# A change to a kernel

A Trainium2 kernel in raw Bass. Each change is traced through the code before it is run; then its result is given, and at the end why.

## The inputs

From the reference program:

~~~python
kernel_name = 'mk_sandwich_d1_jaxref_r8_d1d55c'
~~~

The reference program's inputs, by name, type and shape:

~~~text
L0_attn_x: float32 [4, 1024, 128]
L0_attn_W_dq: float32 [128, 32]
L0_attn_W_uq: float32 [32, 128]
L0_attn_W_dkv: float32 [128, 32]
L0_attn_W_uk: float32 [32, 128]
L0_attn_W_uv: float32 [32, 128]
L0_attn_W_o: float32 [128, 128]
L0_ffn_wqkv: float32 [2, 128, 1536]
L0_ffn_q_scale: float32 [2, 64]
L0_ffn_k_scale: float32 [2, 64]
L0_ffn_wo: float32 [2, 512, 128]
L0_ffn_ln_g: float32 [2, 128]
L0_ffn_ln_b: float32 [2, 128]
L0_ffn_w1: float32 [2, 128, 682]
L0_ffn_b1: float32 [2, 682]
L0_ffn_w2: float32 [2, 341, 128]
L0_ffn_b2: float32 [2, 128]
~~~

## The kernel

This version passes the check below. Parts that the changes do not touch are left out, as marked.

~~~python
from contextlib import ExitStack
import numpy as np
import concourse.bass as bass
from concourse import mybir
F32 = mybir.dt.float32
BF16 = mybir.dt.bfloat16
ALU = mybir.AluOpType
ACT = mybir.ActivationFunctionType
AX = mybir.AxisListType
B, S, D = 4, 1024, 128
P = 128
NT = B * S // P
TB = S // P
NCH = NT // 4
NH, DK, DC = 16, 8, 32
HG = 4
NG = NH // HG
# ... lines 18 to 20 left out
NM = 3 * HG
# ... lines 22 to 26 left out
DEPTH, HEADS, DH, WIN = 2, 8, 64, 64
# ... lines 28 to 33 left out
def ge(eng, sem, count):
    if isinstance(count, int) and count <= 0:
# ... lines 36 to 40 left out
def load_group(sp, io, sb, b, g):
    into = sb["stack_in"][g]
    q_src = io["q_parts"][b, g].rearrange("a d j n -> (a d) (j n)").unsqueeze(1).broadcast_to((3 * DK, 3, HG * S))
    k_src = io["k_parts"][b, g].rearrange("d r j n -> (d r) (j n)").unsqueeze(0).broadcast_to((3, 3 * DK, HG * S))
# ... lines 45 to 47 left out
    sp.dma_start(sb["vs"][g][:, 0:TB * HG * VA], sb["v_all"][:, g, bass.ts(b, TB), :].rearrange("p t a -> p (t a)")).then_inc(into, 16)
def project(nc, io, sb):
    with ExitStack() as ctx:
        def tile(name, shape, dt=F32):
            return ctx.enter_context(nc.sbuf_tensor(name, shape, dt))
        def sem(name):
            return ctx.enter_context(nc.semaphore(name))
# ... lines 55 to 81 left out
        def _(sp):
# ... lines 83 to 85 left out
            sp.dma_start(sb["x"][:, 8:NT, :], x_v[:, 8:NT, :]).then_inc(x_in[2], 16)
# ... lines 87 to 108 left out
        def _(act):
# ... lines 110 to 125 left out
            def copy_v(c, par):
                act.wait_ge(v_done, c + 1)
                if isinstance(c, int) and c == 0:
                    act.wait_ge(ones_set, 3)
                for g in range(NG):
                    src = psV[:, :].rearrange("p (t g j d) -> p g t j d", t=4, g=NG, j=HG)[:, g]
# ... lines 132 to 136 left out
            pipelined(act, NCH, 2, [(2, copy_xnT), (1, normal), (3, copy_v)])
        @block.gpsimd
        def _(pool):
# ... lines 140 to 148 left out
            pipelined(pool, NCH, 2, [(0, powers)])
        @block.vector
        def _(dve):
            dve.memset(sb["v_all"][:, :, :, :], 1.0).then_inc(ones_set, 1)
            def mean(c, par):
                if isinstance(c, int) and c < 3:
                    dve.wait_ge(x_in[c], 16)
                for t in range(4):
                    i = dve.bn_stats(stats[:, par, t, :], sb["x"][:, c * 4 + t, :])
                i.then_inc(stats_done, 1)
                dve.wait_ge(stats_done, c + 1)
                at_least(dve, shift_done, 0, c, -1)
                at_least(dve, rstd_done, 0, c, -1)
                carry_wait(dve, sb)
                for t in range(4):
                    i = dve.bn_aggr(mv[:, par, t, :], stats[:, par, t, :])
                i.then_inc(mean_done, 1)
            def shifts(c, par):
                dve.wait_ge(rstd_done, c + 1)
                at_least(dve, xn_done, 0, c, -1)
                dve.scalar_tensor_tensor(out=shift[:, par, :], in0=mv[:, par, :, 0], scalar=-1.0, in1=rstd[:, par, :],
                                         op0=ALU.mult, op1=ALU.mult).then_inc(shift_done, 1)
            def cut(c, par, w):
                if w == 0 and (not isinstance(c, int) or c >= 2):
                    dve.wait_ge(parts_out[par], (c - par) * (8 * 6))
                dve.wait_ge(qk_done, 2 * c + w + 1)
                dve.tensor_copy(parts[:, par, w, 0, :], psQK[:, w, :]).then_inc(hi_done, 1)
                dve.wait_ge(hi_done, 2 * c + w + 1)
                dve.tensor_tensor(rem[:, par, w, :], psQK[:, w, :], parts[:, par, w, 0, :], ALU.subtract).then_inc(rem1_done, 1)
                dve.wait_ge(rem1_done, 2 * c + w + 1)
                dve.tensor_copy(parts[:, par, w, 1, :], rem[:, par, w, :]).then_inc(mid_done, 1)
                dve.wait_ge(mid_done, 2 * c + w + 1)
                dve.tensor_tensor(parts[:, par, w, 2, :], rem[:, par, w, :], parts[:, par, w, 1, :], ALU.subtract).then_inc(parts_done, 1)
            def copy_weights():
                dve.wait_ge(w_done, 1)
                for w in range(2):
                    dve.tensor_copy(w_heads[:, w, :].rearrange("p (g d j) -> p g d j", g=NG, j=HG),
                                    psQK[:, w, 0:D].rearrange("p (g j d) -> p g d j", g=NG, j=HG)).then_inc(w_copied, 1)
                dve.tensor_copy(w_heads[:, 2, :], psQK[:, 1, D:2 * D]).then_inc(w_copied, 1)
            def cut_q(c, par):
                if isinstance(c, int) and c == 0:
                    copy_weights()
                cut(c, par, 0)
            def cut_k(c, par):
                cut(c, par, 1)
            pipelined(dve, NCH, 2, [(3, cut_q), (1, shifts), (0, mean), (3, cut_k)])
        @block.tensor
        def _(pe):
            pe.wait_ge(w_in, 16 * 6)
            pe.transpose(psC[0:2 * DC, 0:P], sb["w_down"], sb["ident"]).then_inc(down_turned, 1)
            pe.wait_ge(down_copied, 1)
            pe.matmul(psQK[:, 0, 0:D], w_downT[0:DC, :], sb["w_uq"][0:DC, :], start=True, stop=True)
            pe.matmul(psQK[:, 1, 0:2 * D], w_downT[DC:2 * DC, :], sb["w_ukv"][DC:2 * DC, :], start=True, stop=True).then_inc(w_done, 1)
            def transposes(c, par):
                at_least(pe, xn_done, 0, c, 1)
                at_least(pe, xnT_copied, 0, c, -1)
                for t in range(4):
                    i = pe.transpose(psT[:, par, t * P:(t + 1) * P], xn[:, par, t, :], sb["ident"])
                i.then_inc(xnT_done, 1)
            def heads(c, par):
                if isinstance(c, int) and c == 0:
                    pe.wait_ge(w_copied, 3)
                at_least(pe, xnT_copied, 0, c, 1)
                for w in range(2):
                    if not isinstance(c, int) or c > 0:
                        pe.wait_ge(rem1_done, 2 * c + w - 1)
                    pe.matmul(psQK[:, w, :], w_heads[:, w, :], xnT[:, par, :], start=True, stop=True).then_inc(qk_done, 1)
                if not isinstance(c, int) or c > 0:
                    pe.wait_ge(v_copied, c)
                for t in range(4):
                    i = pe.matmul(psV[:, t * P:(t + 1) * P], xnT[:, par, t * P:(t + 1) * P], w_heads[:, 2, :], start=True, stop=True)
                i.then_inc(v_done, 1)
            pipelined(pe, NCH, 2, [(2, transposes), (3, heads)])
MAX_UNITS = [(i, j, kc) for i in range(TB) for j in range(HG) for kc in range(i // 4 + 1)]
EXP_GROUPS = [(qc, kt) for qc in range(2) for kt in range(4 * qc + 4)]
NMU, NEG_ = len(MAX_UNITS), len(EXP_GROUPS)
NEU = NEG_ * HG
NM_A = sum(1 for i, _, _ in MAX_UNITS if i < 4)
assert NMU == NEU
def attend(nc, io, sb):
    with ExitStack() as ctx:
        def tile(name, shape, dt=F32):
            return ctx.enter_context(nc.sbuf_tensor(name, shape, dt))
        def sem(name):
            return ctx.enter_context(nc.semaphore(name))
# ... lines 234 to 240 stand in the diff
        nmT = tile("a_nmT", [NM, S], BF16)
        rec = tile("a_rec", [P, 2, 4, HG])
        spare = tile("a_spare", [P, 6])
        psM = ctx.enter_context(nc.psum_tensor("a_psM", [P, 3, 512], F32))
        psE = ctx.enter_context(nc.psum_tensor("a_psE", [P, 3, 512], F32))
        psO = ctx.enter_context(nc.psum_tensor("a_psO", [P, 2, 512], F32))
        psOb = psO[:, :, :].bitcast(BF16)
        nm_in = [sem("nm_in_a"), sem("nm_in_b")]
        max_ready, max_read = sem("max_ready"), sem("max_read")
        score_ready, exp_done, av_done = sem("score_ready"), sem("exp_done"), sem("av_done")
        nm_step, nm_parts, nm_T, nm_copied = sem("nm_step"), sem("nm_parts"), sem("nm_T"), sem("nm_copied")
        o_copied, o_T, rec_done, o_read = sem("o_copied"), sem("o_T"), sem("rec_done"), sem("o_read")
        pad_set = sem("pad_set")
        C_MAX, C_EXP, C_AV, C_O, C_T, C_R = 3, 3, 3, 2, 2, 2
        block = ctx.enter_context(nc.Block())
        NSTAGE = B * NG
        @block.sync
        def _(sp):
            def send_maxima(s, g, half):
                sp.wait_ge(nm_copied, 2 * s + half + 1)
                cols = slice(512 * half, 512 * half + 512)
                sp.dma_start(qs[ROWS:ROWS + NM, g, :, cols], nmT[:, cols].unsqueeze(1).broadcast_to((NM, HG, 512))).then_inc(nm_in[half], 16)
            for g in range(1, NG):
                load_group(sp, io, sb, 0, g)
            for par in range(2):
                sp.wait_ge(sb["parts_out"][par], 16 * 6 * (NCH // 2))
            send_maxima(0, 0, 0)
            with sp.Fori(0, B - 1) as b:
                for g in range(NG):
                    e = b * NG + g
                    send_maxima(e, g, 1)
                    send_maxima(e + 1, (g + 1) % NG, 0)
                    sp.wait_ge(av_done, e * NEG_ + NEG_ + C_AV)
                    load_group(sp, io, sb, b + 1, g)
            for g in range(NG):
                e = (B - 1) * NG + g
                send_maxima(e, g, 1)
                if g < NG - 1:
                    send_maxima(e + 1, g + 1, 0)
            for half in range(2):
                sp.wait_ge(nm_in[half], 16 * NSTAGE)
        @block.gpsimd
        def _(pool):
            for g in range(NG):
                pool.memset(vs[g][:, TB * HG * VA:], 0.0).then_inc(pad_set, 1)
        @block.tensor
        def _(pe):
            pe.wait_ge(sb["const_in"], 64)
            pe.wait_ge(pad_set, NG)
            def max_unit(s, g, u):
                i, j, kc = MAX_UNITS[u]
                n = min(512, (i + 1) * P - 512 * kc)
                out = psM[:, u % 3, 0:n]
                diag = kc == i // 4
                pe.wait_ge(max_read, s * NMU + (u + 1))
                mm = pe.matmul(out, qs[:, g, j, i * P:(i + 1) * P], ks[:, g, j, 512 * kc:512 * kc + n],
                               start=True, stop=not diag)
                if diag:
                    mm = pe.matmul(out[:, n - P:n], sb["ident_b"], sb["mask_q"], start=False, stop=True)
                mm.then_inc(max_ready, 1)
            def score(e, g, n, j):
                qc, kt = EXP_GROUPS[n]
                q0 = max(512 * qc, kt * P)
                w = 512 * (qc + 1) - q0
                diag = kt * P >= 512 * qc
                u = n * HG + j
                pe.wait_ge(exp_done, e * NEU + (u + 1))
                out = psE[:, u % 3, 0:w]
                mm = pe.matmul(out, ks[:, g, j, kt * P:(kt + 1) * P], qs[:, g, j, q0:q0 + w], start=True, stop=not diag)
                if diag:
                    mm = pe.matmul(out[:, 0:P], sb["ident_b"], sb["mask_k"], start=False, stop=True)
                mm.then_inc(score_ready, 1)
            def values(e, g, n):
                qc, kt = EXP_GROUPS[n]
                q0 = max(0, kt * P - 512 * qc)
                pe.wait_ge(exp_done, e * NEU + (n + 1) * HG + C_EXP)
                if kt == 0:
                    pe.wait_ge(o_read, e * 2 + qc + 1)
                    if isinstance(e, int) and e == 0:
                        pe.wait_ge(nm_copied, qc + 1)
                for j in range(HG):
                    mm = pe.matmul(psO[32 * j:32 * j + 32, qc, q0:512],
                                   vs[g][:, kt * HG * VA + j * VA:kt * HG * VA + j * VA + 32],
# ... lines 324 to 326 left out
            def turn_maxima(s, half):
                pe.wait_ge(nm_parts, 2 * s + half + 1)
                pe.wait_ge(o_copied, 2 * s - 1 + half + C_O)
                for t in range(4):
                    i = 4 * half + t
                    mm = pe.transpose(psOb[0:NM, half, t * P:(t + 1) * P], nmp[:, i, :, :].rearrange("p j a -> p (j a)"), sb["ident_b"])
# ... lines 333 to 340 left out
            def slot(e, g, first, more):
# ... lines 342 to 344 left out
                for n in range(NEG_):
                    if n == 0:
                        pe.wait_ge(nm_in[0], 16 * e + 16)
                    if n == 4:
                        pe.wait_ge(nm_in[1], 16 * e + 16)
                    for j in range(HG):
                        score(e, g, n, j)
                        if more:
                            max_unit(e + 1, g1, n * HG + j)
                    if n:
                        values(e, g, n - 1)
                    elif not first:
                        values(e - 1, (g - 1) % NG, NEG_ - 1)
                    if n == 1:
                        turn_maxima(e, 1)
                    if n == 3 and not first:
                        turn_outputs(e - 1, 1, True)
                    if n == 5 and more:
                        turn_maxima(e + 1, 0)
                    if n == 7:
                        turn_outputs(e, 0, more)
            pe.wait_ge(sb["stack_in"][0], 16 * GROUP_LOADS)
            for u in range(NMU):
                max_unit(0, 0, u)
                if u == NM_A + 6:
                    turn_maxima(0, 0)
            slot(0, 0, True, True)
            with pe.Fori(0, B - 1) as b:
                for k in range(1, NG + 1):
                    slot(b * NG + k, k % NG, False, True)
            for g in range(1, NG):
                slot((B - 1) * NG + g, g, False, g < NG - 1)
            values(NSTAGE - 1, NG - 1, NEG_ - 1)
            turn_outputs(NSTAGE - 1, 1, False)
        @block.scalar
        def _(act):
            def exps(e, n):
                qc, kt = EXP_GROUPS[n]
                w = 512 * (qc + 1) - max(512 * qc, kt * P)
                act.wait_ge(av_done, e * NEG_ + (n + 1))
                for j in range(HG):
                    u = n * HG + j
                    act.wait_ge(score_ready, e * NEU + (u + 1))
                    act.activation(prob[n % 3][:, j, 0:w], psE[:, u % 3, 0:w], ACT.Exp, scale=SCALE0).then_inc(exp_done, 1)
            def copy_maxima(s, half):
                act.wait_ge(nm_T, 2 * s + half + 1)
                if not isinstance(s, int) or s > 0:
                    act.wait_ge(nm_in[half], 16 * s)
                cols = slice(512 * half, 512 * half + 512)
                act.activation(nmT[:, cols], psOb[0:NM, half, 0:512], ACT.Copy).then_inc(nm_copied, 1)
            def copy_outputs(e, qc):
                act.wait_ge(av_done, e * NEG_ + (4 if qc == 0 else NEG_) + C_AV)
                act.wait_ge(o_T, 2 * e + qc - 1 + C_T)
                act.activation(oT[:, qc, :], psO[:, qc, :], ACT.Copy).then_inc(o_copied, 1)
            def slot(e, first, more):
                for n in range(NEG_):
                    exps(e, n)
                    if n == 0 and not first:
                        copy_outputs(e - 1, 1)
                    if n == 1:
                        copy_maxima(e, 1)
                    if n == 4:
                        copy_outputs(e, 0)
                    if n == 6 and more:
                        copy_maxima(e + 1, 0)
            copy_maxima(0, 0)
            slot(0, True, True)
            with act.Fori(0, B - 1) as b:
                for k in range(1, NG + 1):
                    slot(b * NG + k, False, True)
            for g in range(1, NG):
                slot((B - 1) * NG + g, False, g < NG - 1)
            copy_outputs(NSTAGE - 1, 1)
        @block.vector
        def _(dve):
            dve.memset(spare[:, 0:1], 0.0).then_inc(max_read, C_MAX)
            dve.memset(spare[:, 1:2], 0.0).then_inc(exp_done, C_EXP)
            dve.memset(spare[:, 2:3], 0.0).then_inc(av_done, C_AV)
            dve.memset(spare[:, 3:4], 0.0).then_inc(o_copied, C_O)
            dve.memset(spare[:, 4:5], 0.0).then_inc(o_T, C_T)
            dve.memset(spare[:, 5:6], 0.0).then_inc(o_read, C_R)
            def maximum(s, u):
# ... lines 427 to 433 stand in the diff
                part = [nmp[:, tiles, :, a].rearrange("p i j -> p (i j)") for a in range(3)]
# ... lines 435 to 441 stand in the diff
                    ge(dve, nm_T, 2 * s + half - 1)
                    dve.tensor_copy(part[0], nm[:, half, :]).then_inc(nm_step, 1)
                if k == 2:
                    dve.tensor_tensor(nmr[:, half, :], nm[:, half, :], part[0], ALU.subtract).then_inc(nm_step, 1)
                if k == 3:
                    dve.tensor_copy(part[1], nmr[:, half, :]).then_inc(nm_step, 1)
                if k == 4:
                    dve.tensor_tensor(part[2], nmr[:, half, :], part[1], ALU.subtract).then_inc(nm_parts, 1)
            def outputs(b, e, g, qc):
                ps = psO[:, qc, :].rearrange("p (t j c) -> p t j c", t=4, j=HG)
                dve.wait_ge(o_T, 2 * e + qc + 1 + C_T)
                dve.reciprocal(rec[:, qc, :, :], ps[:, :, :, DK]).then_inc(rec_done, 1)
                dve.wait_ge(rec_done, 2 * e + qc + 1)
                out = sb["o_tok"][:, bass.ts(b * 2 + qc, 4), g * HG * DK:(g + 1) * HG * DK].rearrange("p t (j d) -> p t j d", d=DK)
                dve.tensor_tensor(out, ps[:, :, :, 0:DK], rec[:, qc, :, :].unsqueeze(3).broadcast_to((P, 4, HG, DK)), ALU.mult).then_inc(o_read, 1)
            def slot(b, e, g, first, more):
                for u in range(NMU):
                    if more:
                        maximum(e + 1, u)
                    if u < 5:
                        cut_maxima(e, 1, u)
                    if u == 14 and not first:
                        outputs(b if g else b - 1, e - 1, (g - 1) % NG, 1)
                    if NM_A <= u < NM_A + 5 and more:
                        cut_maxima(e + 1, 0, u - NM_A)
                    if u == 30:
                        outputs(b, e, g, 0)
            for u in range(NMU):
                maximum(0, u)
                if NM_A <= u < NM_A + 5:
                    cut_maxima(0, 0, u - NM_A)
            slot(0, 0, 0, True, True)
            with dve.Fori(0, B - 1) as b:
                for k in range(1, NG + 1):
                    slot(b + k // NG, b * NG + k, k % NG, False, True)
            for g in range(1, NG):
                slot(B - 1, (B - 1) * NG + g, g, False, g < NG - 1)
            outputs(B - 1, NSTAGE - 1, NG - 1, 1)
def pipelined(eng, n, ring, steps):
    deepest = max(lag for lag, _ in steps)
    first = -(-(deepest + ring) // ring) * ring
    last = n // ring * ring
    def slot(s, place, whole):
        for lag, fn in steps:
            if whole or 0 <= s - lag < n:
                fn(s - lag, (place - lag) % ring)
    first = min(first, last)
    for s in range(first):
        slot(s, s % ring, False)
    if first < last:
        with eng.Fori(first // ring, last // ring) as k:
            for r in range(ring):
                slot(k * ring + r, r, True)
    for s in range(last, n + deepest):
        slot(s, s % ring, False)
def at_least(eng, sem, base, t, k):
    if isinstance(t, int) and t + k <= 0:
        return
    eng.wait_ge(sem, base + t + k)
WINDOW_LOADS = 16 * (4 + 4 * DEPTH)
def load_window_weights(sp, io, sb):
    loads = [(sb["cos"], io["c_cos"]), (sb["sin"], io["c_sin"]), (sb["mask_w"], io["c_mask_w"]), (sb["carry"], io["c_carry"])]
    for l in range(DEPTH):
        loads += [(sb["wqkv"][:, l * 3 * INNER:(l + 1) * 3 * INNER], io["wqkv"][l]),
                  (sb["wo"][:, l * 4 * D:(l + 1) * 4 * D].rearrange("p (c n) -> p c n", n=D), io["wo"][l].rearrange("(c p) n -> p c n", p=P))]
        loads += [(sb["scales"][:, l, w, :], io[name][l:l + 1, :].broadcast_to((P, DH))) for w, name in ((0, "q_scale"), (1, "k_scale"))]
    for dst, src in loads:
        sp.dma_start(dst, src).then_inc(sb["w_in"], 16)
def load_mlp_weights(nc, sp, io, sb, layer):
    w_in, w2, b1 = sb["f_in"], sb["w2"], sb["b1"]
    sp.dma_start(sb["w1"], io["w1"][layer]).then_inc(w_in, 16)
    w2_l = io["w2"][layer]
    sp.dma_start(w2[:, 0:2, :], w2_l[0:2 * HC, :].rearrange("(c p) n -> p c n", p=HC)).then_inc(w_in, 16)
    sp.dma_start(w2[0:HCS[2], 2, :], w2_l[2 * HC:HID, :]).then_inc(w_in, 16)
    b1_l = io["b1"][layer].rearrange("(w n) -> w n", w=2)
    with nc.allow_non_contiguous_dma("a bias to a partition each"):
        for w in range(2):
            for c in range(3):
                sp.dma_start(b1[0:HCS[c], w, c:c + 1], b1_l[w, c * HC:c * HC + HCS[c]].unsqueeze(1)).then_inc(w_in, 16)
        sp.dma_start(sb["lg"], io["ln_g"][layer].unsqueeze(1)).then_inc(w_in, 16)
        sp.dma_start(sb["lb"], io["ln_b"][layer].unsqueeze(1)).then_inc(w_in, 16)
    sp.dma_start(sb["b2"], io["b2"][bass.ds(layer, 1), :].broadcast_to((P, D))).then_inc(w_in, 16)
    sp.dma_start(sb["shift"], io["c_shift"]).then_inc(w_in, 16)
    sp.dma_start(sb["carry_m"], io["c_carry_m"]).then_inc(w_in, 16)
def mix(nc, io, sb):
    with ExitStack() as ctx:
        def tile(name, shape, dt=F32):
            return ctx.enter_context(nc.sbuf_tensor(name, shape, dt))
        def sem(name):
            return ctx.enter_context(nc.semaphore("m_" + name))
# ... lines 532 to 554 left out
        def _(pe):
# ... lines 556 to 569 left out
            pipelined(pe, NCH, 4, [(1, turn), (1, project_out)])
        @block.scalar
        def _(act):
# ... lines 573 to 589 left out
            pipelined(act, NCH, 4, [(1, copy), (0, stage), (3, normal_a), (5, layers_input)])
        @block.gpsimd
        def _(pool):
# ... lines 593 to 600 left out
            pipelined(pool, NCH, 4, [(3, powers(1)), (1, powers(0))])
        @block.vector
        def _(dve):
# ... lines 604 to 607 left out
                                         op0=ALU.mult, op1=ALU.mult).then_inc(shift_done[w], 1)
            def moments(w, c, p, source):
                for t in range(4):
                    i = dve.bn_stats(stats[:, w, p, t, :], source(t))
                i.then_inc(stats_done[w], 1)
                at_least(dve, stats_done[w], 0, c, 1)
                carry_wait(dve, sb)
                for t in range(4):
                    i = dve.bn_aggr(mv[:, w, p, t, :], stats[:, w, p, t, :])
                i.then_inc(mean_done[w], 1)
            def moments_a(c, r):
                at_least(dve, a_done, 0, c, 1)
                moments(0, c, r, lambda t: psA[:, r, t * P:(t + 1) * P])
            def shifts_a(c, r):
                shifts(0, c, r)
            def shifts_x(c, r):
                shifts(1, c, r)
            def residual(c, r):
                p = r % 2
                at_least(dve, an_done, 0, c, 1)
                x = sb["x"][:, bass.ts(c, 4), :]
                dve.tensor_tensor(x, x, an[:, p, :, :], ALU.add).then_inc(x1_done, 1)
                at_least(dve, x1_done, 0, c, 1)
                moments(1, c, r, lambda t: sb["x"][:, c * 4 + t, :])
            pipelined(dve, NCH, 4, [(1, moments_a), (3, residual), (4, shifts_x), (2, shifts_a)])
def window(nc, io, sb, layer):
    base = layer * NT
    with ExitStack() as ctx:
        def tile(name, shape, dt=F32):
            return ctx.enter_context(nc.sbuf_tensor(name, shape, dt))
        def sem(name):
            return ctx.enter_context(nc.semaphore("w_" + name))
        wqkv, wo = sb["wqkv"], sb["wo"]
        cos, sin = tile("w_cos", [P, TB, 2, DH]), tile("w_sin", [P, TB, 2, DH])
        xc = tile("w_xc", [P, 2, D])
        hT = tile("w_hT", [P, 2, P + 1])
        sq = tile("w_sq", [P, 2 * INNER])
        ss, ssm, rn = tile("w_ss", [P, 2, 16]), tile("w_ssm", [P, 2, 16]), tile("w_rn", [P, 2, 16])
        raw = tile("w_raw", [P, 2, 2 * INNER])
        t1, t2 = tile("w_t1", [P, 2 * INNER]), tile("w_t2", [P, 2 * INNER])
        rot = tile("w_rot", [P, 2, 2 * INNER])
        qT, kT = tile("w_qT", [P, 2, 4, P]), tile("w_kT", [P, 2, 4, KEYS])
        v = [tile(f"w_v{r}", [P, INNER]) for r in range(4)]
        vb = [tile(f"w_vb{r}", [P, INNER]) for r in range(4)]
        nmx, bias = tile("w_nmx", [P, 2, HEADS]), tile("w_bias", [P, 2, HEADS])
        den, rden = tile("w_den", [P, 2, HEADS]), tile("w_rden", [P, 2, HEADS])
        prob = tile("w_prob", [P, 2, 2, 4, P])
        pT = tile("w_pT", [P, 2, 4, P])
        oT = tile("w_oT", [P, 4, P])
        psQK = ctx.enter_context(nc.psum_tensor("w_psQK", [P, 2, 512], F32))
        psV = ctx.enter_context(nc.psum_tensor("w_psV", [P, 512], F32))
        psT = ctx.enter_context(nc.psum_tensor("w_psT", [P, 2, 512], F32))
        psS = ctx.enter_context(nc.psum_tensor("w_psS", [P, 2, 512], F32))
        psO = ctx.enter_context(nc.psum_tensor("w_psO", [P, 512], F32))
        w_in, tables, zeroed = sb["w_in"], sem("tables"), sem("zeroed")
        xc_in = [sem("xc_in0"), sem("xc_in1")]
        vb_in = [sem(f"vb_in{r}") for r in range(4)]
        xT_done, hT_copied, carried = sem("xT_done"), sem("hT_copied"), sem("carried")
        qk_done, v_done, sq_done, ss_done, ssm_done, rn_done = (sem(x) for x in ("qk_done", "v_done", "sq_done", "ss_done", "ssm_done", "rn_done"))
        v_copied, raw_done, t1_done, t2_done, rot_done, unit_done = (sem(x) for x in ("v_copied", "raw_done", "t1_done", "t2_done", "rot_done", "unit_done"))
        qkT_done, qT_copied, kT_copied, prev_copied = sem("qkT_done"), sem("qT_copied"), sem("kT_copied"), sem("prev_copied")
        s_done, max_done, bias_done, exp_done = sem("s_done"), sem("max_done"), sem("bias_done"), sem("exp_done")
        rden_done, prob_done = sem("rden_done"), sem("prob_done")
        pT_done, pT_copied = [sem("pT_done0"), sem("pT_done1")], [sem("pT_copied0"), sem("pT_copied1")]
        av_done, oT_copied, y_done, xf_done = sem("av_done"), sem("oT_copied"), sem("y_done"), sem("xf_done")
        block = ctx.enter_context(nc.Block())
        def halves(eng, s, t, k):
            if isinstance(t, int) and 2 * t + k <= 0:
                return
            eng.wait_ge(s, base * 2 + t * 2 + k)
        def slots(eng, slot):
            for s in range(8):
                slot(s, s % 4, False)
            with eng.Fori(2, NT // 4 - 1) as k:
                for r in range(4):
                    slot(k * 4 + r, r, True)
            for s in range(NT - 4, NT + 4):
                slot(s, s % 4, False)
        @block.sync
        def _(sp):
# ... lines 688 to 703 stand in the diff
                p = r % 2
                pe.wait_ge(xc_in[p], (base + t - p) * 8 + 16)
                at_least(pe, pT_copied[0], base, t, -4)
                at_least(pe, hT_copied, base, t, 0)
                pe.transpose(psT[:, 0, 0:P], xc[:, p, :], sb["ident"]).then_inc(xT_done, 1)
            def project_qk(t, r, w):
                if w == 0:
                    at_least(pe, hT_copied, base, t, 1)
                    at_least(pe, carried, base, t, 1)
                    at_least(pe, raw_done, base, t, 0)
                pe.matmul(psQK[:, w, :], hT[:, r % 2, 0:P], wqkv[:, bass.ds(layer * (3 * INNER) + w * INNER, INNER)], start=True, stop=True).then_inc(qk_done, 1)
            def project_v(t, r):
                at_least(pe, v_copied, base, t, 0)
                pe.matmul(psV[:, :], hT[:, r % 2, 0:P], wqkv[:, bass.ds(layer * (3 * INNER) + 2 * INNER, INNER)], start=True, stop=True).then_inc(v_done, 1)
            def turn_qk(t, r):
                at_least(pe, unit_done, base, t, 1)
                at_least(pe, hT_copied, base, t, 4 if not isinstance(t, int) else min(4, NT - t))
                at_least(pe, pT_copied[1], base, t, -1)
                for w in range(2):
                    for c in range(4):
                        i = pe.transpose(psT[:, w, c * P:(c + 1) * P], rot[:, r % 2, w * INNER + c * P:w * INNER + (c + 1) * P], sb["ident"])
                i.then_inc(qkT_done, 1)
            def scores(t, r, w):
                p = r % 2
                if w == 0:
                    at_least(pe, qT_copied, base, t, 1)
                    at_least(pe, kT_copied, base, t, 1)
                    at_least(pe, prev_copied, base, t, 1)
                halves(pe, exp_done, t, w - 1)
                pe.matmul(psS[:, w, :].rearrange("p (c k) -> p c k", c=4), sb["ident_b"],
                          sb["mask_w"][:, t % TB, :].unsqueeze(1).broadcast_to((P, 4, P)), start=True, stop=False, skip_group_check=True)
                rows = slice(DH * w, DH * w + DH)
                for c in range(4):
                    cols = slice(c * P, (c + 1) * P)
                    lower = kT[rows, p, c, :].rearrange("p (a k) -> p a k", a=3)[:, 0:3:2, :]
                    pe.matmul(psS[0:WIN, w, cols].rearrange("p (a k) -> p a k", a=2), qT[rows, p, c, 0:WIN], lower,
                              start=False, stop=True, skip_group_check=True)
                    i = pe.matmul(psS[WIN:P, w, cols], qT[rows, p, c, WIN:P], kT[rows, p, c, 0:P], start=False, stop=True, skip_group_check=True)
                i.then_inc(s_done, 1)
            def turn_p(t, r, b):
                p = r % 2
                if b == 0:
                    at_least(pe, prob_done, base, t, 1)
                    for copied in (qT_copied, kT_copied):
                        at_least(pe, copied, base, t, 1 if isinstance(t, int) and t == NT - 1 else 2)
                for i4 in range(4):
                    i = pe.transpose(psT[:, b, i4 * P:(i4 + 1) * P], prob[:, p, i4 % 2, 2 * b + i4 // 2, :], sb["ident"])
                i.then_inc(pT_done[b], 1)
            def values(t, r, b):
                at_least(pe, pT_copied[b], base, t, 1)
                if b == 0:
                    at_least(pe, xf_done, base, t, 0)
                    pe.wait_ge(vb_in[r], (base + t - r) * 8 + 32)
                    if not isinstance(t, int) or t > 0:
                        rb = (r - 1) % 4
                        pe.wait_ge(vb_in[rb], (base + t - 1 - rb) * 8 + 32)
                for u, src in ((0, vb[r]), (1, v[r])):
                    for i4 in range(4):
                        h = 4 * b + i4
                        c, w = h // 2, h % 2
                        i = pe.matmul(psO[DH * w:DH * w + DH, c * P + WIN * u:c * P + WIN * (u + 1)], src[:, h * DH:(h + 1) * DH],
                                      pT[:, b, i4, WIN * u:WIN * (u + 1)], start=True, stop=True, skip_group_check=True)
                i.then_inc(av_done, 1)
            def out(t, r):
                at_least(pe, oT_copied, base, t, 1)
                for c in range(4):
                    i = pe.matmul(psO[:, 0:P], oT[:, c, :], wo[:, bass.ds(layer * (4 * D) + c * D, D)], start=(c == 0), stop=(c == 3), skip_group_check=True)
                i.then_inc(y_done, 1)
            def slot(s, r, whole):
                def runs(t):
                    return whole or 0 <= t < NT
                r2, r3 = (r - 2) % 4, (r - 3) % 4
                if runs(s):
                    project_qk(s, r, 0)
                    project_qk(s, r, 1)
                if runs(s - 2):
                    turn_qk(s - 2, r2)
                if runs(s - 4):
                    out(s - 4, r)
                if runs(s):
# ... lines 784 to 802 left out
        def _(act):
# ... lines 804 to 819 left out
            def copy_v(t, r):
                at_least(act, v_done, base, t, 1)
                halves(act, av_done, t, -6)
                if not isinstance(t, int) or t >= 4:
# ... lines 824 to 844 left out
            def slot(s, r, whole):
                def runs(t):
                    return whole or 0 <= t < NT
# ... lines 848 to 865 left out
            act.wait_ge(zeroed, layer * 3 + 3)
# ... lines 867 to 870 left out
        def _(pool):
            def rotate(t, r):
# ... lines 873 to 875 left out
                for half in range(2):
                    for w in range(2):
                        tab = sin[:, t % TB, w, half * 32:half * 32 + 32].unsqueeze(1).broadcast_to((P, HEADS, 32))
                        i = pool.tensor_tensor(out[:, w, :, half, :], src[:, w, :, 1 - half, :], tab, ALU.mult)
# ... lines 880 to 889 left out
            pool.wait_ge(tables, layer * 6 + 6)
            pipelined(pool, NT, 4, [(0, rotate), (0, norms)])
        @block.vector
        def _(dve):
# ... lines 894 to 897 left out
            for w in range(2):
                sc = sb["scales"][:, bass.ds(layer, 1), w, :].broadcast_to((P, TB, DH))
                dve.tensor_tensor(cos[:, :, w, :], sb["cos"][:, :, w, :], sc, ALU.mult).then_inc(tables, 1)
                for half in range(2):
                    sc = sb["scales"][:, bass.ds(layer, 1), w, 32 - 32 * half:64 - 32 * half].broadcast_to((P, TB, 32))
                    part = slice(32 * half, 32 * half + 32)
                    dve.tensor_tensor(sin[:, :, w, part], sb["sin"][:, :, w, part], sc, ALU.mult).then_inc(tables, 1)
            dve.wait_ge(zeroed, layer * 3 + 3)
            dve.wait_ge(tables, layer * 6 + 6)
            def carry(t, r):
# ... lines 908 to 910 left out
                dve.tensor_scalar(hT[WIN:P, p, 0:1], hT[WIN:P, 1 - p, P:P + 1], sb["carry"][WIN:P, bass.ds(t % TB, 1)], None,
                                  ALU.mult).then_inc(carried, 1)
            def sums(t, r):
                at_least(dve, sq_done, base, t, 1)
                dve.tensor_reduce(ss[:, r % 2, :], sq[:, :].rearrange("p (h d) -> p h d", d=DH), AX.X, ALU.add).then_inc(ss_done, 1)
# ... lines 916 to 918 left out
            def cosines(t, r):
                at_least(dve, raw_done, base, t, 1)
                at_least(dve, rot_done, base, t, 0)
                dve.tensor_tensor(t1[:, :].rearrange("p (w h d) -> p w h d", w=2, d=DH), raw[:, r % 2, :].rearrange("p (w h d) -> p w h d", w=2, d=DH),
                                  cos[:, t % TB, :, :].unsqueeze(2).broadcast_to((P, 2, HEADS, DH)), ALU.mult).then_inc(t1_done, 1)
# ... lines 924 to 936 left out
            def maxima(t, r, w):
# ... lines 938 to 940 left out
                dve.tensor_reduce(nmx[:, p, ns], psS[:, w, :].rearrange("p (c k) -> p c k", c=4), AX.X, ALU.max).then_inc(max_done, 1)
# ... lines 942 to 958 left out
            def slot(s, r, whole):
                def runs(t):
                    return whole or 0 <= t < NT
# ... lines 962 to 985 left out
def mlp(nc, io, sb, layer):
    base = layer * NCH
    with ExitStack() as ctx:
        def tile(name, shape, dt=F32):
            return ctx.enter_context(nc.sbuf_tensor(name, shape, dt))
        def sem(name):
            return ctx.enter_context(nc.semaphore("f_" + name))
# ... lines 993 to 1007 left out
        def units(eng, s, c, k, per=3):
            if isinstance(c, int) and per * c + k <= 0:
# ... lines 1010 to 1013 left out
        def _(pe):
# ... lines 1015 to 1047 left out
            pe.wait_ge(w_in, (layer + 1) * LOADS)
            pe.wait_ge(last_set, (layer + 1) * 3)
            pipelined(pe, NCH, 2, [(0, shift_half), (3, down), (1, turn), (2, up)])
        @block.gpsimd
        def _(pool):
# ... lines 1053 to 1058 left out
            pipelined(pool, NCH, 2, [(0, powers)])
        @block.scalar
        def _(act):
            act.wait_ge(w_in, (layer + 1) * LOADS)
# ... lines 1063 to 1072 left out
            pipelined(act, NCH, 2, [(1, affine), (2, gelu)])
        @block.vector
        def _(dve):
# ... lines 1076 to 1112 left out
            dve.wait_ge(last_set, layer * 3 + 1)
# ... lines 1114 to 1116 left out
            dve.wait_ge(w_in, (layer + 1) * LOADS)
            pipelined(dve, NCH, 2, [(3, residual), (0, statistics), (2, gated), (0, norm)])
def last_norm(nc, io, sb):
    with ExitStack() as ctx:
        def tile(name, shape, dt=F32):
            return ctx.enter_context(nc.sbuf_tensor(name, shape, dt))
        def sem(name):
            return ctx.enter_context(nc.semaphore("l_" + name))
# ... lines 1125 to 1141 left out
        def _(pool):
# ... lines 1143 to 1148 left out
            pipelined(pool, NCH, 2, [(0, powers)])
        @block.vector
        def _(dve):
# ... lines 1152 to 1161 left out
            def finish(c, r):
# ... lines 1163 to 1168 left out
                if not isinstance(c, int) or c >= 2:
                    dve.wait_ge(y_out[p], (c - p) * 8)
                dve.tensor_tensor(y[:, p, :, :], yn[:, p, :, :], sb["x"][:, bass.ts(c, 4), :], ALU.add).then_inc(y_done, 1)
            pipelined(dve, NCH, 2, [(0, moments), (1, finish)])
def latent_attention_and_window_layers(nc, io):
    io["q_parts"] = nc.dram_tensor("q_parts", (B, NG, 3, DK, HG, S), BF16).ap()
    io["k_parts"] = nc.dram_tensor("k_parts", (B, NG, DK, 3, HG, S), BF16).ap()
    with ExitStack() as ctx:
        def tile(name, shape, dt=F32):
            return ctx.enter_context(nc.sbuf_tensor(name, shape, dt))
        sb = {
            "x": tile("x_sb", [P, NT, D])[:, :, :],
# ... lines 1181 to 1185 left out
            "carry": tile("carry", [P, TB])[:, :],
            "xf": tile("xf_sb", [P, NT, D])[:, :, :],
            "o_tok": tile("o_tok", [P, NT, D])[:, :, :],
            "w_o": tile("w_o", [P, D])[:, :],
        }
        with ExitStack() as first:
            def early(name, shape, dt=F32):
                return first.enter_context(nc.sbuf_tensor(name, shape, dt))[:]
# ... lines 1194 to 1198 left out
            sb["v_all"] = early("v_all", [P, NG, NT, HG * VA])
            sb["qs"] = early("a_qs", [KROWS, NG, HG, S], BF16)
            sb["ks"] = early("a_ks", [KROWS, NG, HG, S], BF16)
            sb["vs"] = [early(f"a_vs{g}", [P, TB * HG * VA + VPAD]) for g in range(NG)]
# ... lines 1203 to 1208 left out
        sb["mask_w"] = tile("mask_w", [P, TB, P], BF16)[:, :, :]
        sb["wqkv"], sb["wo"] = tile("w_wqkv", [P, DEPTH * 3 * INNER])[:, :], tile("w_wo", [P, DEPTH * 4 * D])[:, :]
        sb["scales"] = tile("w_scales", [P, DEPTH, 2, DH])[:, :, :, :]
        sb["cos"], sb["sin"] = tile("cos_given", [P, TB, 2, DH])[:, :, :, :], tile("sin_given", [P, TB, 2, DH])[:, :, :, :]
# ... lines 1213 to 1218 left out
        with nc.Fori(0, DEPTH) as layer:
            window(nc, io, sb, layer)
            mlp(nc, io, sb, layer)
        last_norm(nc, io, sb)
def constants():
# ... lines 1224 to 1228 left out
    c["c_zero"] = np.zeros((KROWS - ROWS, HG, S), bf)
    sel = np.zeros((KROWS - ROWS, NG, HG, S), bf)
    for h in range(HG):
# ... lines 1232 to 1235 left out
    mask = np.broadcast_to(ok[:, None, :], (P, TB, P)).copy()
    mask[:WIN, 0, WIN:] = False
    c["c_mask_w"] = np.where(mask, 0.0, NEG).astype(bf)
    c["c_carry"] = np.broadcast_to((np.arange(TB) > 0).astype(f), (P, TB)).copy()
# ... lines 1240 to 1242 left out
    half = np.arange(0, DH, 2, dtype=f)
    inv = (f(1.0) / np.power(f(10000.0), half / f(DH))).astype(f)
    t = np.arange(S, dtype=f)
    freqs = (t[:, None] * inv[None, :]).astype(f)
    base = ((half + f(0.4 * DH)) / f(1.4 * DH)).astype(f)
# ... lines 1248 to 1253 left out
    for name, x in (("c_cos", cosines), ("c_sin", sines)):
        c[name] = np.ascontiguousarray(x.reshape(TB, P, 2, DH).transpose(1, 0, 2, 3).astype(f))
# ... lines 1256 to 1260 left out
def kernel(**inputs):
# ... lines 1262 to 1265 left out
    arrays, io = {}, {}
    given = {short: np.ascontiguousarray(inputs[name]) for short, name in _INS.items()}
    for short, a in {**given, **constants()}.items():
        arrays["in_" + short] = a
        io[short] = nc.dram_tensor("in_" + short, a.shape, mybir.dt.from_np(a.dtype), kind="ExternalInput").ap()
    io["out"] = nc.dram_tensor("out_x", (B, S, D), F32, kind="ExternalOutput").ap()
    latent_attention_and_window_layers(nc, io)
    return run(nc, [arrays], core_ids=[0]).results[0]["out_x"]
~~~

## The check

Each version is built for the chip and then run in the instruction-level simulator with its race detector on. The run must end, and the outputs must be finite and agree with the reference within bounds. A version can fail by a data race, a semaphore race, a deadlock, NaN or inf, wrong values, a read of memory that it has not written, or a refusal by the build. The simulator fills memory that was never written with NaN and refuses most reads of bytes that still belong to an earlier tile.

## Change 1, to the kernel above

~~~diff
--- before.py
+++ after.py
@@ -234,7 +234,7 @@
         qs, ks, vs = sb["qs"], sb["ks"], sb["vs"]
         prob = [tile(f"a_prob{r}", [P, HG, 512]) for r in range(3)]
         oT = tile("a_oT", [P, 2, 512])
-        mx = tile("a_mx", [P, 2, TB, HG, 2])
+        mx = tile("a_mx", [P, TB, HG, 2])
         nm = tile("a_nm", [P, 2, 4 * HG])
         nmr = tile("a_nmr", [P, 2, 4 * HG])
         nmp = tile("a_nmp", [P, TB, HG, 3], BF16)
@@ -427,7 +427,7 @@
                 i, j, kc = MAX_UNITS[u]
                 n = min(512, (i + 1) * P - 512 * kc)
                 dve.wait_ge(max_ready, s * NMU + (u + 1))
-                dve.tensor_reduce(mx[:, 0, i, j, kc:kc + 1], psM[:, u % 3, 0:n], AX.X, ALU.max).then_inc(max_read, 1)
+                dve.tensor_reduce(mx[:, i, j, kc:kc + 1], psM[:, u % 3, 0:n], AX.X, ALU.max).then_inc(max_read, 1)
             def cut_maxima(s, half, k):
                 step = s * 8 + 4 * half
                 tiles = slice(4 * half, 4 * half + 4)
@@ -435,7 +435,7 @@
                 if k == 0:
                     upto = NM_A if half == 0 else NMU
                     dve.wait_ge(max_read, s * NMU + upto + C_MAX)
-                    dve.tensor_reduce(nm[:, half, :], mx[:, 0, tiles, :, 0:half + 1].rearrange("p i j k -> p (i j) k"), AX.X, ALU.max, negate=True).then_inc(nm_step, 1)
+                    dve.tensor_reduce(nm[:, half, :], mx[:, tiles, :, 0:half + 1].rearrange("p i j k -> p (i j) k"), AX.X, ALU.max, negate=True).then_inc(nm_step, 1)
                     return
                 dve.wait_ge(nm_step, step + k)
                 if k == 1:
@@ -688,16 +688,15 @@
             def load_x(t, r):
                 at_least(sp, xT_done, base, t, -1)
                 sp.dma_start(xc[:, r % 2, :], sb["xf"][:, t, :]).then_inc(xc_in[r % 2], 16)
+                if isinstance(t, int) and t == 3:
+                    load_mlp_weights(nc, sp, io, sb, layer)
             def spread_v(t, r):
                 at_least(sp, v_copied, base, t, 1)
                 halves(sp, av_done, t, -4)
                 sp.dma_start(vb[r][0:WIN, :], v[r][0:WIN, :]).then_inc(vb_in[r], 16)
                 sp.dma_start(vb[(r + 1) % 4][WIN:P, :], v[r][WIN:P, :]).then_inc(vb_in[r], 16)
             sp.wait_ge(zeroed, layer * 3 + 3)
-            for t in range(2):
-                load_x(t, t)
-            load_mlp_weights(nc, sp, io, sb, layer)
-            pipelined(sp, NT, 4, [(0, lambda t, r: None if isinstance(t, int) and t < 2 else load_x(t, r)), (2, spread_v)])
+            pipelined(sp, NT, 4, [(0, load_x), (2, spread_v)])
         @block.tensor
         def _(pe):
             def turn_x(t, r):
~~~

### Trace

1. The diff, in order.
 - `a_mx` goes from [P, 2, TB, HG, 2] to [P, TB, HG, 2] in fp32.
 - In `maximum`, the output becomes `mx[:, i, j, kc:kc + 1]`. The source `psM[:, u % 3, 0:n]` and semaphores `max_ready` and `max_read` stay.
 - In `cut_maxima`, step k == 0, the input becomes `mx[:, tiles, :, 0:half + 1]`. The output `nm` and `nm_step` stay.
 - In `window`, on the sync engine, `load_x` gains `if isinstance(t, int) and t == 3: load_mlp_weights(...)`.
 - The early loop `for t in range(2): load_x(t, t)`, the direct `load_mlp_weights` call and the skipping lambda go. `pipelined(sp, NT, 4, [(0, load_x), (2, spread_v)])` replaces them. This touches `xc`, `xc_in`, `xT_done`, `f_in` and the MLP weight buffers.

2. Size and shape of `mx`. The old tile holds 2*8*4*2*4 = 512 bytes per partition and the new one 256 bytes, so space only shrinks. Tiles allocated after it move down by 256 bytes, which keeps fp32 and bf16 starts on their element sizes.

3. Indices of the writer. `MAX_UNITS` has i in 0..7, j in 0..3 and kc in 0..i//4, so kc is 0 or 1. For u = 0 the output is `mx[:, 0, 0, 0:1]`, shape [128, 1]. For the last unit, i = 7, j = 3, kc = 1, it is `mx[:, 7, 3, 1:2]`, the last element of the row. All are in bounds, and each is a [P, 1] result of a reduce over [P, n], as in the old form.

4. Indices of the reader. For half 0, `tiles` is 0..3 and the last slice 0:1, giving [P, 4, 4, 1]. The units with i < 4 write exactly kc = 0. For half 1, `tiles` is 4..7 and the slice 0:2, and units with i >= 4 write kc = 0 and kc = 1. Nothing unwritten is read. The rearrange merges i with step 8 and j with step 2; 8 = 4*2, so `(i j)` is one step of 2 with count 16. Reduced over k, it gives 16 values, the width of `nm[:, half, :]`.

5. Was the removed dimension a double buffer? The removed lines both use literal index 0, in the write and in the read, so copy 1 was never touched. Could a write for stage e+1 still overtake a read for stage e? In `slot`, at u = 0, `maximum(e + 1, 0)` comes before `cut_maxima(e, 1, 0)`. It writes tile 0, while the half 1 read covers tiles 4..7. Tile 4 is first rewritten at u = NM_A, which is 16, after that read, whose completion `dve.wait_ge(nm_step, step + k)` in `cut_maxima(e, 1, 1)` has waited for at u = 1. Half 0 of e+1 is read at u = 16, after units 0..15 wrote tiles 0..3. `dve.wait_ge(max_read, s * NMU + upto + C_MAX)` covers the write before the read: for s = 0, half 0, it is 0 + 16 + 3 = 19, and the increments are 3 from the memset plus 16 units. For tile 0, the next overwrite is in the next slot, many waited instructions after the read, whose completion `nm_step` carries to k == 1. The set of bytes shared by write and read is the same relation as before, and these lines order it.

6. The sync engine's schedule. NT = 4*1024/128 = 32. In `pipelined`, deepest = 2, ring = 4, so first = ceil(6/4)*4 = 8 and last = 32. Slots 0..7 are Python integers, then `Fori(2, 8)` covers 8..31, then slots 32 and 33. In the tail, the lag 0 step needs s < 32, so only `spread_v(30)` and `spread_v(31)` run. In the Fori, t is a register expression and `isinstance(t, int)` is false. So t == 3 is met exactly once per layer, outside the inner loop.

7. Are all x loads issued once? Slot 0: `load_x(0, 0)`. Slot 1: `load_x(1, 1)`. Both have t - 1 <= 0, so `at_least` returns with no wait, as the removed loop had. Slot 2: `load_x(2, 2)` after `xT_done >= base + 1`, then `spread_v(0)`. Slot 3: `load_x(3, 3)` after `xT_done >= base + 2`, then the weights, then `spread_v(1)`. Per parity there are 16 loads a layer, 256 increments. TensorE waits `(base + t - p) * 8 + 16`: layer 0, t = 2 gives 32; layer 1, t = 0 gives 256 + 16 = 272. These match.

8. Two DMAs sharing `xc_in[0]`: the Trainium skill's DMA page warns that increments of transfers in flight together can fill each other's count. `load_x(2)` waits for `xT_done` from `turn_x(0)`, which itself waited for 16 on `xc_in[0]`. So only one transfer per semaphore is in flight. A middle trip, t = 10, waits for `xT_done >= base + 9`, which needs x tile 8 to be consumed, likewise. The wait also protects `xc[:, 0, :]` from being overwritten while read.

9. Does moving the weights create a cycle? They are now behind `xT_done >= base + 2`. That needs `turn_x(1)`: x tile 1 is loaded, and `hT_copied >= base + 1` depends on ScalarE's copy of tile 0. Does any window step wait on `f_in`? The printed window code takes `sb["w_in"]`, the window weights' semaphore, and its waits name `zeroed`, `tables` and its own semaphores. The printed waits for `f_in` are in `mlp`, `w_in >= (layer + 1) * LOADS`. Some window lines are left out, and nothing printed suggests a use there. `load_x(3)` and `spread_v(0)` already preceded one another this way, so the sync engine meets no new wait.

10. Count on `f_in`: the helper issues the same DMAs, once per layer, so `(layer + 1) * LOADS` is still reached. The order of completion among them is not relied on, since `mlp` waits for the total.

11. Overwriting of `w1`, `w2`, `b1`, `lg`, `lb`, `b2`, `shift` and `carry_m`: the last readers are the previous layer's `mlp`. The load is now later in the window's block than before, so it moves away from those readers. On the other side, readers in this layer's `mlp` wait for the full `f_in` total. `carry_wait` in `project` and `mix` runs before the layer loop. Window's printed lines read `sb["carry"]`, loaded by `load_window_weights`, not `carry_m`.

12. Register use: `io["w1"][layer]` and the others use the outer loop's `layer`, live throughout the window block, and the call is emitted before the inner Fori. The bias loads stay inside the helper's `allow_non_contiguous_dma`. The DMAs themselves keep shape, dtype and issuing engine.

13. Weighing: the `mx` edit drops an unused copy, and the weight load only slides behind two transposes. The riskiest new placement is the weight DMAs in slot 3, closed on the reader side by `wait_ge(w_in, (layer + 1) * LOADS)` in `mlp` and by the single integer t == 3. The likely result is a pass; what remains is doubt over the unprinted window lines.

Verdict before the run: it passes the check (chance of passing: 96 in 100).

### Result

The version passed the check.

## Why change 1 passed

A near version deadlocked:

~~~text
DeadlockException: Deadlock detected!
simulate(): machine quiescent with 6 timeline(s) still parked — deadlock:
  The program has branches, so an instruction said to be still to come may never run.
  Core 0: PE is stuck at I-30277 (FusedRegOps, just before kernel.py:1018): f_w_in (Sem148) is 0 and must be >= 224. Nothing found on this core adds to it.
  Core 0: ACT is stuck at I-30375 (FusedRegOps, just before kernel.py:1065): f_w_in (Sem148) is 0 and must be >= 224. Nothing found on this core adds to it.
  Core 0: DVE is stuck at I-30420 (FusedRegOps, just before kernel.py:1079): f_w_in (Sem148) is 0 and must be >= 224. Nothing found on this core adds to it.
[cut]
~~~

From that version to this one:

~~~diff
--- before.py
+++ after.py
@@ -689,5 +689,5 @@
                 at_least(sp, xT_done, base, t, -1)
                 sp.dma_start(xc[:, r % 2, :], sb["xf"][:, t, :]).then_inc(xc_in[r % 2], 16)
-                if isinstance(t, int) and t == NT - 4:
+                if isinstance(t, int) and t == 3:
                     load_mlp_weights(nc, sp, io, sb, layer)
             def spread_v(t, r):
~~~

The place that could most easily break is the guard on the weight load. `load_mlp_weights` is now issued only where `isinstance(t, int) and t == 3` holds, so it depends on where `pipelined` passes a Python integer. This rule comes from the code.

With `NT` = 32, ring 4 and deepest lag 2, `first` is 8 and `last` is 32. `load_x` gets integers 0 to 7. Its tiles 8 to 31 come from `with eng.Fori(first // ring, last // ring) as k:`, where `t` is a loop expression. The tail slots 32 and 33 run no `load_x`, because `0 <= s - lag < n` fails. Hence `t == 3` is met once per layer and emits the helper.

The helper issues 3 loads for `w1` and `w2`, 6 for `b1`, 2 for `lg` and `lb`, and 3 for `b2`, `shift` and `carry_m`: 14 DMAs, or 224 increments.

The near version asked for `t == NT - 4`, which is 28 and lies inside the Fori, so no load was emitted. Its message agrees: `f_w_in` is 0, must be >= 224, and "Nothing found on this core adds to it", with PE, ACT and DVE stuck.

The later issue is safe because the printed `mlp` waits ask for `(layer + 1) * LOADS`. In `a_mx`, both old accesses used the constant index 0, so the dropped half was unused.

The trace in hindsight. Step 6 decided it: integers 0 to 7, the Fori over 8 to 31, and a tail without `load_x`. Step 10 said the total "is still reached" without counting; it is 14 DMAs, 224.

Step 13 is false: "the weight load only slides behind two transposes". Slot 2 also runs `spread_v(0)` first, so the weights follow its `v_copied` wait for `base + 1` too. Step 9 is right that "the sync engine meets no new wait", since its waits are the same and in the same order as before. It is incomplete about the weight DMAs: it names only `xT_done >= base + 2`, but they now also stand behind the `xT_done` wait for `base + 1` and that `v_copied` wait.

Steps 9 and 13 rested on left-out window lines. The pass settles, in the simulator, that none of them needs the weights earlier; a chip run is not run.

To carry over. When a one-time action moves into a callback of a partly rolled loop under an `isinstance(t, int)` guard, compute which indices arrive as Python integers and check that the chosen one is among them. Then list every wait now ahead of the action.
